# A change to a kernel

A Trainium2 kernel in Tile. Each change is traced through the code before it is run; then its result is given, and at the end why.

## The inputs

From the reference program:

~~~python
kernel_name = 'mk_flamingo_gated_d1_seqx_r2_6b4097'
~~~

The reference program's inputs, by name, type and shape:

~~~text
x: float32 [16, 224, 512]
ctx_768: float32 [16, 750, 384]
mask_BxS2_bk0: bool [16, 750]
g_xattn: float32 [1]
g_ffn: float32 [1]
L0_xattn_W_q: float32 [512, 512]
L0_xattn_W_k: float32 [384, 512]
L0_xattn_W_v: float32 [384, 512]
L0_xattn_W_o: float32 [512, 512]
L0_xattn_b_o: float32 [512]
L0_ffn_w1: float32 [2048, 512]
L0_ffn_b1: float32 [2048]
L0_ffn_w2: float32 [512, 2048]
L0_ffn_b2: float32 [512]
~~~

## The kernel

This version passes the check below. Parts that the changes do not touch are left out, as marked.

~~~python
from contextlib import ExitStack
import concourse.bass as bass
import concourse.tile as tile
from concourse import mybir
from concourse.masks import make_identity
from concourse._compat import with_exitstack
F32 = mybir.dt.float32
BF16 = mybir.dt.bfloat16
AF = mybir.ActivationFunctionType
ALU = mybir.AluOpType
AX = mybir.AxisListType
HEADS = 8
DH = 64
EPS = 1e-5
FMAX = 3.4028234663852886e38
RND = 12582912.0
GROUP = 4
CAPS = (192,) * 8 + (128,) * 8
F8 = mybir.dt.float8e4
def order_batches(ctx, tc, sh, mask, x, context):
    nc = tc.nc
    P = 128
    B, J = mask.shape
    S = x.shape[1]
    NJ = 6
    TJ = J // NJ
    const = sh.const
    sel = ctx.enter_context(tc.tile_pool(name="sel", bufs=1))
    ps = ctx.enter_context(tc.tile_pool(name="ps_sel", bufs=1, space=bass.MemoryType.PSUM))
    m8 = sel.tile([B, J], mask.dtype, name="m8")
    nc.sync.dma_start(m8, mask)
    m = sel.tile([B, J], BF16, name="m")
    def numbers(tile, pattern, base, step):
        nc.gpsimd.iota(
            tile, pattern=pattern, base=base, channel_multiplier=step, allow_small_or_imprecise_dtypes=True
        )
    number = sel.tile([B, 1], F32, name="number")
    numbers(number, [[0, 1]], 0, 1)
    across = sel.tile([B, B], F32, name="across")
    numbers(across, [[1, B]], 0, 0)
    number_of = sel.tile([B, P], F32, name="number_of")
    numbers(number_of, [[0, P]], 0, 1)
    spread_no = sel.tile([P, 4, 8], F32, name="spread_no")
    start = sel.tile([P, B], F32, name="start")
    numbers(start, [[-S, B]], 0, 0)
    at = sel.tile([P, 4, 8], F32, name="at_token")
    numbers(at, [[7 * P, 4], [P, 8]], 0, 1)
    def spread(dst, src, first, second):
        by4 = src.rearrange("p (g s) -> p g s", s=4)
        first.tensor_copy(
            dst.rearrange("p g (s two) -> p g s two", two=2), by4.unsqueeze(3).to_broadcast([P, 4, 4, 2])
        )
        first.tensor_copy(dst[96:128, :, 1:2], by4[96:128, :, 1:2])
        first.tensor_copy(dst[64:128, :, 3:4], by4[64:128, :, 2:3])
        second.tensor_copy(dst[32:64, :, 5:6], by4[32:64, :, 3:4])
        second.tensor_copy(dst[64:128, :, 5:6], by4[64:128, :, 3:4])
    spread(spread_no, start, nc.gpsimd, nc.gpsimd)
    nc.gpsimd.tensor_tensor(at, at, spread_no, ALU.add)
    tri = sel.tile([TJ, TJ], BF16, name="tri")
# ... lines 60 to 63 left out
    sh.one = one = const.tile([TJ, TJ], BF16, name="one")
    nc.gpsimd.memset(one, 1.0)
    cap = sel.tile([1, B], F32, name="cap")
    nc.gpsimd.memset(cap[:, :8], CAPS[0] + 0.5)
    nc.gpsimd.memset(cap[:, 8:], CAPS[8] + 0.5)
    kept = sel.tile([B, 1], F32, name="kept_of")
    nc.vector.tensor_reduce(kept, m8, AX.X, ALU.add)
    nc.gpsimd.tensor_copy(m, m8)
    key = sel.tile([B, 1], F32, name="key")
    nc.vector.scalar_tensor_tensor(key, kept, float(B), number, ALU.mult, ALU.add)
    diag = sel.tile([B, B], F32, name="diag")
    nc.vector.tensor_scalar(diag, sh.ident[:B, :B], key, None, ALU.mult)
    pk = ps.tile([B, B], F32, name="pk")
    nc.tensor.matmul(pk, lhsT=sh.ones[:B, :B], rhs=diag, start=True, stop=True)
    above = sel.tile([B, B], F32, name="above")
    nc.vector.tensor_scalar(above, pk, key, None, ALU.is_gt)
    rank = sel.tile([B, 1], F32, name="rank")
    nc.vector.tensor_reduce(rank, above, AX.X, ALU.add)
    perm = sel.tile([B, B], F32, name="perm")
    nc.vector.tensor_scalar(perm, across, rank, None, ALU.is_equal)
    kept_bc = sel.tile([B, P], F32, name="kept_bc")
    nc.vector.tensor_scalar(kept_bc, sh.ones[:B, :], kept, None, ALU.mult)
    perm16 = sel.tile([B, B], BF16, name="perm16")
    nc.gpsimd.tensor_copy(perm16, perm)
    po = ps.tile([P, 2, B], F32, name="po")
    nc.tensor.matmul(po[:, 0, :], lhsT=kept_bc, rhs=perm, start=True, stop=True)
    nc.tensor.matmul(po[:, 1, :], lhsT=number_of, rhs=perm, start=True, stop=True)
    pm = ps.tile([P, NJ, B], F32, name="pm")
    for n in range(NJ):
        nc.tensor.matmul(pm[:TJ, n, :], lhsT=m[:, n * TJ : (n + 1) * TJ], rhs=perm16, start=True, stop=True)
    mT = sel.tile([TJ, NJ, B], BF16, name="mT")
    nc.scalar.copy(mT, pm[:TJ])
    pc = ps.tile([P, NJ, B], F32, name="pc")
    nc.tensor.matmul(pc[:TJ], lhsT=tri, rhs=mT, start=True, stop=False)
    for k in range(1, NJ):
        nc.tensor.matmul(pc[:TJ, k:, :], lhsT=one, rhs=mT[:, : NJ - k, :], start=False, stop=(k == NJ - 1))
    sh.upto = const.tile([TJ, NJ, B], F32, name="upto")
    nc.scalar.copy(sh.upto, pc[:TJ])
    sh.slots = const.tile([P, 2, B], F32, name="slots")
    nc.vector.tensor_copy(sh.slots, po)
    odd = sel.tile([1, 2, B], F32, name="odd")
    nc.vector.tensor_tensor(odd[:, 0, :], sh.slots[0:1, 0, :], cap, ALU.is_gt)
    nc.vector.tensor_scalar(odd[:, 1, :], sh.slots[0:1, 0, :], 0.5, None, ALU.is_lt)
    odds = sel.tile([1, 1], F32, name="odds")
    nc.vector.tensor_reduce(odds, odd, AX.XY, ALU.add)
    n_odd = const.tile([1, 1], mybir.dt.int32, name="n_odd")
    nc.vector.tensor_copy(n_odd, odds)
    where = sel.tile([P, 4, 8], F32, name="where")
    spread(where, sh.slots[:, 1, :], nc.vector, nc.gpsimd)
    sh.token = const.tile([P, 4, 8], mybir.dt.int32, name="token")
# ... lines 114 to 121 left out
    sh.n_odd = nc.values_load(n_odd[0:1, 0:1], min_val=0, max_val=2 * B)
# ... lines 123 to 125 left out
def flamingo_gated_kernel(
# ... lines 127 to 135 left out
    w_v: bass.AP,
    w_o: bass.AP,
    b_o: bass.AP,
    w1: bass.AP,
# ... lines 140 to 143 left out
):
    nc = tc.nc
    P = 128
    D = x.shape[2]
    C = context.shape[2]
    FF = w1.shape[0]
    ND, NC, NF = D // P, C // P, FF // P
    sh = Shared()
    sh.FF, sh.D = FF, D
    sh.const = const = ctx.enter_context(tc.tile_pool(name="const", bufs=1))
    sh.w1_dram, sh.w2_dram = w1, w2
    sh.ident = const.tile([P, P], F32, name="ident")
    sh.ident16 = const.tile([P, P], BF16, name="ident16")
    sh.ones = const.tile([P, P], F32, name="ones")
    sh.mhalf = const.tile([P, 2], F32, name="mhalf")
    sh.wk = const.tile([P, NC, D], F32, name="wk_sb")
    sh.wv = const.tile([P, NC, D], F32, name="wv_sb")
    sh.wq = const.tile([P, ND, D], F32, name="wq_sb")
    sh.wo = const.tile([P, ND, D], F32, name="wo_sb")
    sh.w1T = const.tile([P, ND, FF], F8, name="w1T")
    sh.w2T = const.tile([P, NF, D], F8, name="w2T")
    sh.bo = const.tile([P, D], F32, name="bo_bc")
    sh.b1 = const.tile([P, FF], F32, name="b1_bc")
    sh.b2 = const.tile([P, D], F32, name="b2_bc")
    sh.tgates = const.tile([P, 2], F32, name="tgates")
    gates = const.tile([P, 2], F32, name="gates")
    nc.gpsimd.memset(sh.ones, 1.0)
    make_identity(nc, sh.ident)
    with ExitStack() as stage:
        order_batches(stage, tc, sh, mask, x, context)
    nc.vector.tensor_copy(sh.ident16, sh.ident)
    nc.gpsimd.memset(sh.mhalf, -0.5)
    nc.sync.dma_start(sh.wq, w_q.rearrange("(c p) i -> p c i", p=P))
    nc.sync.dma_start(sh.wk, w_k.rearrange("(c p) i -> p c i", p=P))
    nc.sync.dma_start(sh.wv, w_v.rearrange("(c p) i -> p c i", p=P))
    nc.sync.dma_start(gates[:, 0:1], g_xattn.partition_broadcast(P))
    nc.sync.dma_start(gates[:, 1:2], g_ffn.partition_broadcast(P))
    nc.scalar.activation(sh.tgates, gates, AF.Tanh)
    def late_loads():
        nc.sync.dma_start(sh.bo, b_o.partition_broadcast(P))
        nc.sync.dma_start(sh.b2, b2.partition_broadcast(P))
        nc.sync.dma_start(sh.wo, w_o.rearrange("(c p) i -> p c i", p=P))
        nc.sync.dma_start(sh.b1, b1.partition_broadcast(P))
    with tc.If(sh.n_odd == 0) as few:
        with ExitStack() as stage:
            compact_path(stage, tc, sh, x, context, out, late_loads)
    with few.Else():
        with ExitStack() as stage:
            late_loads()
            dense_path(stage, tc, sh, x, context, mask, out)
def ternary_weights(tc, sh, gen, evict):
    nc = tc.nc
    P = 128
    FF, D = sh.FF, sh.D
    w1, w2, w1T, w2T, ones, ident16, const = sh.w1_dram, sh.w2_dram, sh.w1T, sh.w2T, sh.ones, sh.ident16, sh.const
    inv_sw = []
    with tc.tile_pool(name="prep", bufs=2) as prep:
        NPC = 4
        W = FF * D // P // NPC
        for wi, wsrc in enumerate((w1, w2)):
            raws = []
            sums = const.tile([P, NPC], F32, name=f"wsums_{wi}")
            for k in range(NPC):
                raw = prep.tile([P, W], F32, tag="raw", name=f"raw_{wi}_{k}", bufs=6)
                rows = wsrc.shape[0] // NPC
                nc.sync.dma_start(
                    raw.rearrange("p (a d) -> p a d", d=wsrc.shape[1]),
                    wsrc[k * rows : (k + 1) * rows, :].rearrange("(a p) d -> p a d", p=P),
                )
                nc.vector.tensor_reduce(
                    sums[:, k : k + 1], raw, AX.X, ALU.add, apply_absolute_value=True
                )
                raws.append(raw)
            tot = const.tile([P, 1], F32, name=f"wtot_{wi}")
            nc.vector.tensor_reduce(tot, sums, AX.X, ALU.add)
            pt = gen([P, 1], F32, f"wtotp_{wi}")
            nc.tensor.matmul(pt, lhsT=ones, rhs=tot, start=True, stop=True)
            mean = const.tile([P, 1], F32, name=f"wmean_{wi}")
            nc.vector.tensor_scalar(mean, pt, 1.0 / (FF * D), 1e-5, ALU.mult, ALU.max)
            sw = const.tile([P, 1], F32, name=f"sw_{wi}")
            nc.vector.reciprocal(sw, mean)
            isw = const.tile([P, 1], F32, name=f"isw_{wi}")
            nc.vector.reciprocal(isw, sw)
            inv_sw.append(isw)
            for k in range(NPC):
                raw = raws[k]
                nc.vector.tensor_scalar(raw, raw, sw, -1.0, ALU.mult, ALU.max)
                nc.vector.tensor_scalar(raw, raw, 1.0, RND, ALU.min, ALU.add)
                wq16 = prep.tile([P, W], BF16, tag="wq16", name=f"wq16_{wi}_{k}")
                nc.scalar.activation(wq16, raw, AF.Copy, bias=-RND)
                if wi == 0:
                    for half in range(2):
                        pt = gen([P, 2, 4, P], BF16, f"w1p_{k}_{half}")
                        for dd in range(2):
                            for a in range(4):
                                at = a * D + (2 * half + dd) * P
                                nc.tensor.transpose(pt[:, dd, a, :], wq16[:, at : at + P], ident16)
                        evict(
                            w1T[:, 2 * half : 2 * half + 2, k * 4 * P : (k + 1) * 4 * P],
                            pt.rearrange("p d a f -> p d (a f)"),
                        )
                else:
                    for half in range(2):
                        pt = gen([P, 8, P], BF16, f"w2p_{k}_{half}")
                        for f in range(8):
                            at = (8 * half + f) * P
                            nc.tensor.transpose(pt[:, f, :], wq16[:, at : at + P], ident16)
                        evict(w2T[:, 8 * half : 8 * half + 8, k * P : (k + 1) * P], pt)
    return inv_sw
def dense_path(ctx, tc, sh, x, context, mask, out):
    nc = tc.nc
    P = 128
    B, S, D = x.shape
    _, J, C = context.shape
    FF = sh.FF
    NQ = 2
    TQ = S // NQ
    NJ = 6
    TJ = J // NJ
    JH = J // 2
    ND = D // P
    NC = C // P
    NF = FF // P
    NP = HEADS // 2
    NB = 512
    ident, ident16, mhalf = sh.ident, sh.ident16, sh.mhalf
    wk_sb, wv_sb, wq_sb, wo_sb, w1T, w2T = sh.wk, sh.wv, sh.wq, sh.wo, sh.w1T, sh.w2T
    bo_bc, b1_bc, b2_bc, tgates = sh.bo, sh.b1, sh.b2, sh.tgates
    bo_bc, b1_bc, b2_bc, tgates = bo_bc[:TQ], b1_bc[:TQ], b2_bc[:TQ], tgates[:TQ]
    pa = ctx.enter_context(tc.tile_pool(name="pa", bufs=1))
    ps_sim = ctx.enter_context(tc.tile_pool(name="ps_sim", bufs=2, space=bass.MemoryType.PSUM))
    ps_gen = ctx.enter_context(tc.tile_pool(name="ps_gen", bufs=3, space=bass.MemoryType.PSUM))
    ps_av = ctx.enter_context(tc.tile_pool(name="ps_av", bufs=1, space=bass.MemoryType.PSUM))
    turn = [0]
    def evict(dst, src):
        turn[0] += 1
        kind = {"saturate": False} if dst.dtype == F8 else {}
        if turn[0] % 2:
            nc.vector.tensor_copy(dst, src, **kind)
        else:
            nc.scalar.copy(dst, src, **kind)
    def gen(shape, dtype, name):
        return ps_gen.tile(shape, dtype, tag="gen", name=name)
    def load_context(b):
        ctx_sb = pa.tile([TJ, NJ, C], F32, tag="ctx", name=f"ctx_{b}")
        nc.sync.dma_start(ctx_sb, context[b].rearrange("(n p) c -> p n c", p=TJ))
        return ctx_sb
    ctx0 = load_context(0)
    live = {}
    def steps_context(b, ctx_sb=None):
        st = live.setdefault(b, {})
        def load():
            st["ctx"] = ctx_sb if ctx_sb is not None else load_context(b)
            st["ctxT"] = pa.tile([P, NC, J], F32, tag="ctxT", name=f"ctxT_{b}")
            st["kT"] = pa.tile([P, NP, J], F32, tag="kv", name=f"kT_{b}", bufs=3)
        def trans(c, h):
            pt = gen([P, JH], F32, f"ctxp_{b}_{c}_{h}")
            for n in range(3):
                nc.tensor.transpose(
                    pt[:, n * TJ : (n + 1) * TJ],
                    st["ctx"][:, 3 * h + n, c * P : (c + 1) * P],
                    ident[:TJ, :TJ],
                )
            evict(st["ctxT"][:, c, h * JH : (h + 1) * JH], pt)
        def keys(p, h):
            pk = gen([P, JH], F32, f"kp_{b}_{p}_{h}")
            for c in range(NC):
                nc.tensor.matmul(
                    pk,
                    lhsT=wk_sb[:, c, p * P : (p + 1) * P],
                    rhs=st["ctxT"][:, c, h * JH : (h + 1) * JH],
                    start=(c == 0),
                    stop=(c == NC - 1),
                )
            evict(st["kT"][:, p, h * JH : (h + 1) * JH], pk)
        steps = [load]
        steps += [lambda c=c, h=h: trans(c, h) for h in range(2) for c in range(NC)]
        steps += [lambda p=p, h=h: keys(p, h) for p in range(NP) for h in range(2)]
        return steps
    def values(b):
        st = live[b]
        v_sb = pa.tile([TJ, NJ, D], F32, tag="kv", name=f"v_{b}", bufs=3)
        for n in range(NJ):
            pv = gen([TJ, D], F32, f"vp_{b}_{n}")
            for c in range(NC):
                nc.tensor.matmul(
                    pv,
                    lhsT=st["ctxT"][:, c, n * TJ : (n + 1) * TJ],
                    rhs=wv_sb[:, c, :],
                    start=(c == 0),
                    stop=(c == NC - 1),
                )
            evict(v_sb[:, n, :], pv)
        st["v"] = v_sb
    for step in steps_context(0, ctx0):
        step()
    values(0)
    inv_sw = ternary_weights(tc, sh, gen, evict)
    pb = ctx.enter_context(tc.tile_pool(name="pb", bufs=1))
    def small(name, n=1):
        return pb.tile([TQ, n], F32, tag=f"s{n}", name=name, bufs=24 if n == 1 else 4)
    def rsqrt_into(dst, src, scale):
        nc.gpsimd.tensor_scalar(dst, src, scale, EPS, ALU.mult, ALU.add)
        nc.gpsimd.tensor_tensor(dst, dst, mhalf[:TQ, 0:1], ALU.pow)
    def layernorm(dst, src, name):
        stats = small(f"bs_{name}", 6)
        nc.vector.bn_stats(stats, src)
        mv = small(f"mv_{name}", 2)
        nc.vector.bn_aggr(mv, stats)
        rstd = small(f"rs_{name}")
        rsqrt_into(rstd, mv[:, 1:2], 1.0)
        nc.vector.tensor_scalar(dst, src, mv[:, 0:1], rstd, ALU.subtract, ALU.mult)
    def row(name):
        return pb.tile([TQ, D], F32, tag="row", name=name, bufs=4)
    def steps_query(b):
        st = live.setdefault(b, {})
        def load():
            st["y"] = []
            for q in range(NQ):
                y = pb.tile([TQ, D], F32, tag="y", name=f"y_{b}_{q}", bufs=2 * GROUP + 2)
                nc.sync.dma_start(y, x[b, q * TQ : (q + 1) * TQ, :])
                st["y"].append(y)
            mb = pb.tile([TQ, J], F32, tag="mask", name=f"mask_{b}", bufs=2)
            nc.gpsimd.dma_start(mb, mask[b].partition_broadcast(TQ))
            nc.gpsimd.tensor_scalar(mb, mb, -1.0, FMAX, ALU.add, ALU.mult)
            st["mask"] = mb
            st["qT"] = pb.tile([P, NP, S], F32, tag="qT", name=f"qT_{b}", bufs=2)
            st["xn"] = []
        def norm(q):
            xn = row(f"xn_{b}_{q}")
            layernorm(xn, st["y"][q], f"x_{b}_{q}")
            st["xn"].append(xn)
        def trans(q):
            if q == 0:
                st["xnT"] = pb.tile([P, ND, S], F32, tag="xnT", name=f"xnT_{b}", bufs=1)
            pt = gen([P, ND, TQ], F32, f"xnp_{b}_{q}")
            for d in range(ND):
                nc.tensor.transpose(
                    pt[:, d, :], st["xn"][q][:, d * P : (d + 1) * P], ident[:TQ, :TQ]
                )
            evict(st["xnT"][:, :, q * TQ : (q + 1) * TQ], pt)
        def query(p):
            pq = gen([P, S], F32, f"qp_{b}_{p}")
            for d in range(ND):
                nc.tensor.matmul(
                    pq,
                    lhsT=wq_sb[:, d, p * P : (p + 1) * P],
                    rhs=st["xnT"][:, d, :],
                    start=(d == 0),
                    stop=(d == ND - 1),
                )
            nc.scalar.mul(st["qT"][:, p, :], pq, DH**-0.5)
        steps = [load]
        steps += [lambda q=q: norm(q) for q in range(NQ)]
        steps += [lambda q=q: trans(q) for q in range(NQ)]
        steps += [lambda p=p: query(p) for p in range(NP)]
        return steps
    def scores(b, q, p):
        st = live[b]
        sims = [
            ps_sim.tile([TQ, 2, NB], F32, tag="sim", name=f"sim_{b}_{q}_{p}_{j}") for j in range(2)
        ]
        for h in range(2):
            for j in range(2):
                nc.tensor.matmul(
                    sims[j][:, h, :JH],
                    lhsT=st["qT"][j * DH : (j + 1) * DH, p, q * TQ : (q + 1) * TQ],
                    rhs=st["kT"][j * DH : (j + 1) * DH, p, h * JH : (h + 1) * JH],
                    start=True,
                    stop=True,
                )
        if p == 0:
            st["sum", q] = pb.tile([TQ, HEADS], F32, tag="sum", name=f"sum_{b}_{q}", bufs=3)
        probs = []
        for j in range(2):
            pr = pb.tile([TQ, J], F32, tag="p", name=f"p_{b}_{q}_{p}_{j}", bufs=4)
            nmax = small(f"nm_{b}_{q}_{p}_{j}")
            nc.vector.tensor_tensor_reduce(
                out=pr.rearrange("t (h k) -> t h k", h=2),
                in0=sims[j][:, :, :JH],
                in1=st["mask"].rearrange("t (h k) -> t h k", h=2),
                scale=-1.0,
                scalar=FMAX,
                op0=ALU.add,
                op1=ALU.min,
                accum_out=nmax,
            )
            h = 2 * p + j
            nc.scalar.activation(
                pr, pr, AF.Exp, bias=nmax, scale=-1.0, accum_out=st["sum", q][:, h : h + 1]
            )
            probs.append(pr)
        return probs
    def weighted(b, q, p, probs):
        st = live[b]
        pT = []
        for g in range(3):
# ... lines 441 to 446 left out
            t = pb.tile([TJ, 4, TQ], F32, tag="pT", name=f"pT_{b}_{q}_{p}_{g}", bufs=4)
            evict(t, pt)
            pT.append(t)
        if p == 0:
            st["av", q] = ps_av.tile([TQ, D], F32, tag="av", name=f"av_{b}_{q}")
# ... lines 452 to 462 left out
        if p == NP - 1:
            rec = pb.tile([TQ, HEADS], F32, tag="sum", name=f"rec_{b}_{q}", bufs=3)
# ... lines 465 to 473 left out
    def project(b, q):
        st = live[b]
# ... lines 476 to 480 left out
        xoT = pb.tile([P, ND, TQ], F32, tag="pT", name=f"xoT_{b}_{q}", bufs=4)
# ... lines 482 to 506 left out
    def ffn_norm(b, q):
        nm = f"{b}_{q}"
        f = {}
        xn = row(f"fx_{nm}")
        layernorm(xn, live[b]["y"][q], f"f_{nm}")
        xq = pb.tile([TQ, D], BF16, tag="xq", name=f"xq_{nm}", bufs=2)
        r, sa, f["c1"] = quant_scales(xn, small(f"ss1_{nm}"), xq, D, inv_sw[0], f"1_{nm}")
        nc.vector.tensor_scalar(xn, xn, r, sa, ALU.mult, ALU.mult)
        nc.vector.tensor_scalar(xq, xn, RND, -RND, ALU.add, ALU.add)
        f["xq"] = xq
        return f
    def ffn_up(b, q, f):
# ... lines 519 to 522 left out
        xqT = pb.tile([P, ND, TQ], BF16, tag="xqT", name=f"xqT_{nm}", bufs=2)
        evict(xqT, pt)
        h = pa.tile([TQ, FF], F32, tag="kv", name=f"h_{nm}", bufs=3)
        for g in range(FF // (2 * NB)):
            ph = ps_sim.tile([TQ, 2, NB], F32, tag="sim", name=f"hp_{nm}_{g}")
            for i in range(2):
                at = (2 * g + i) * NB
                for d in range(ND):
# ... lines 531 to 536 left out
                    )
            cols = slice(2 * g * NB, 2 * (g + 1) * NB)
            nc.vector.scalar_tensor_tensor(
                h[:, cols], ph.rearrange("t i n -> t (i n)"), f["c1"], b1_bc[:, cols], ALU.mult, ALU.add
            )
        nc.scalar.activation(h, h, AF.Gelu)
        hq = pb.tile([TQ, FF], BF16, tag="hq", name=f"hq_{nm}", bufs=2)
# ... lines 544 to 548 left out
    def ffn_down(b, q, f):
        nm = f"{b}_{q}"
        hqT = pb.tile([P, NF, TQ], BF16, tag="hqT", name=f"hqT_{nm}", bufs=1)
        for g in range(NF // 8):
            pt = gen([P, 8, TQ], BF16, f"hqp_{nm}_{g}")
            for i in range(8):
                at = (8 * g + i) * P
                nc.tensor.transpose(pt[:, i, :], f["hq"][:, at : at + P], ident16[:TQ, :TQ])
            evict(hqT[:, 8 * g : 8 * g + 8, :], pt)
        po = gen([TQ, D], F32, f"fp_{nm}")
        for k in range(NF):
# ... lines 560 to 564 left out
        nc.vector.scalar_tensor_tensor(o, o, tgates[:, 1:2], live[b]["y"][q], ALU.mult, ALU.add)
        nc.sync.dma_start(out[b, q * TQ : (q + 1) * TQ, :], o)
    for step in steps_query(0):
        step()
    NU = NQ * NP
    for g0 in range(0, B, GROUP):
        batches = range(g0, g0 + GROUP)
        units = [(b, q, p) for b in batches for q in range(NQ) for p in range(NP)]
        probs = scores(*units[0])
        todo = []
        late = []
        for i, (b, q, p) in enumerate(units):
            if q == 0 and p == 0:
                if "v" not in live[b]:
                    values(b)
                todo = steps_context(b + 1) + steps_query(b + 1) if b + 1 < B else []
            u = q * NP + p
            n = -(-len(todo) // (NU - u))
            for step in todo[:n]:
                step()
            todo = todo[n:]
            after = scores(*units[i + 1]) if i + 1 < len(units) else None
            while late:
                project(*late.pop())
            weighted(b, q, p, probs)
            if p == NP - 1:
                late.append((b, q))
            probs = after
        while late:
            project(*late.pop())
        tiles = [(b, q) for b in batches for q in range(NQ)]
# ... lines 596 to 605 left out
def compact_path(ctx, tc, sh, x, context, out, late_loads):
    nc = tc.nc
    P = 128
    B, S, D = x.shape
    _, J, C = context.shape
    FF = sh.FF
    NQ = 2
    TQ = S // NQ
    NJ = 6
    TJ = J // NJ
    ND = D // P
    NC = C // P
    NF = FF // P
    NP = HEADS // 2
    NB = 512
    NTOK = B * S // P
    RING = 4 * S
# ... lines 623 to 626 left out
    pa = ctx.enter_context(tc.tile_pool(name="pa", bufs=1))
    ps_sim = ctx.enter_context(tc.tile_pool(name="ps_sim", bufs=2, space=bass.MemoryType.PSUM))
    ps_gen = ctx.enter_context(tc.tile_pool(name="ps_gen", bufs=4, space=bass.MemoryType.PSUM))
    load = {"v": 0.0, "s": 0.0}
    def evict(dst, src, cols):
        kind = {"saturate": False} if dst.dtype == F8 else {}
        v, s = 80 + 1.2 * cols, 90 + 1.0 * cols
        if load["v"] + v <= load["s"] + s:
            load["v"] += v
            nc.vector.tensor_copy(dst, src, **kind)
        else:
            load["s"] += s
            nc.scalar.copy(dst, src, **kind)
    def gen(shape, dtype, name):
        return ps_gen.tile(shape, dtype, tag="gen", name=name)
    def wide(shape, dtype, name):
        return ps_sim.tile(shape, dtype, tag="sim", name=name)
    def numbers(tile, pattern, base, step):
        nc.gpsimd.iota(
            tile, pattern=pattern, base=base, channel_multiplier=step, allow_small_or_imprecise_dtypes=True
        )
    def pow_half(dst):
        nc.gpsimd.tensor_tensor(dst, dst, sh.mhalf[:, : dst.shape[1]], ALU.pow)
    def small(name, n=2):
        return pa.tile([P, n], F32, tag=f"s{n}", name=name, bufs=24 if n == 2 else 6)
    def token(t):
        return sh.token[:, t // 7, t % 7 : t % 7 + 1]
    x_rows = x.rearrange("b s d -> (b s) d")
    out_rows = out.rearrange("b s d -> (b s) d")
    def fetch_x(dst, t):
        nc.gpsimd.indirect_dma_start(
            out=dst,
            out_offset=None,
            in_=x_rows,
            in_offset=bass.IndirectOffsetOnAxis(ap=token(t), axis=0),
            bounds_check=B * S - 1,
            oob_is_err=False,
        )
    place = pa.tile([P, 256], BF16, name="place")
    numbers(place[:, :192], [[1, 192]], 0, 0)
    numbers(place[:, 192:], [[1, 64]], 128, 0)
    place_f = pa.tile([TQ, 320], BF16, name="place_f")
    numbers(place_f[:, :192], [[1, 192]], 0, 0)
    numbers(place_f[:, 192:], [[1, P]], 0, 0)
    first = pa.tile([P, B], F32, name="first")
# ... lines 672 to 674 left out
    def select(s):
        st = live[s]
        nt = 2 if CAPS[s] > P else 1
        ind = pa.tile([TJ, NJ, 256], BF16, tag="ind", name=f"ind_{s}", bufs=1)
        for n in range(NJ):
# ... lines 680 to 693 left out
        keys = pa.tile([P, 2], I32, tag="keys", name=f"keys_{s}", bufs=3)
        nc.vector.tensor_scalar(
            keys[:, :nt], pi[:, :nt], float(J - 1), first[:, s : s + 1], ALU.min, ALU.add
        )
        st["keys"] = keys
        mb = pa.tile([TQ, 320], F32, tag="mask", name=f"mask_{s}", bufs=1)
        nm = 320 if nt > 1 else P
        nc.vector.tensor_scalar(
            mb[:, :nm], place_f[:, :nm], sh.slots[:TQ, 0, s : s + 1], -FMAX, ALU.is_ge, ALU.mult
        )
        st["mask"] = mb
    def gather(s):
        st = live[s]
        nt = 2 if CAPS[s] > P else 1
        kept = pa.tile([P, 2, C], F32, tag="ctx", name=f"ctx_{s}", bufs=2)
        for t in range(nt):
            nc.gpsimd.indirect_dma_start(
                out=kept[:, t, :],
                out_offset=None,
                in_=kctx,
                in_offset=bass.IndirectOffsetOnAxis(ap=st["keys"][:, t : t + 1], axis=0),
                bounds_check=B * J - 1,
                oob_is_err=False,
            )
        st["ctx"] = kept
    v_rest = []
    for i in range(2):
        t = pa.tile([P, NP, 2, DH], F32, name=f"v_rest_{i}")
        nc.gpsimd.memset(t, 0.0)
        v_rest.append(t)
    def context_pieces(s):
        st = live[s]
        cap = CAPS[s]
        nt = 2 if cap > P else 1
        def trans(c0, c1):
            if c0 == 0:
                st["ctxT"] = pa.tile([P, NC, 256], F32, tag="ctxT", name=f"ctxT_{s}", bufs=1)
                st["kT"] = pa.tile([P, NP, 320], F32, tag="kT", name=f"kT_{s}", bufs=2)
                st["v"] = pa.tile([P, D], F32, tag="v", name=f"v_{s}", bufs=2)
            pt = gen([P, c1 - c0, nt * P], F32, f"ctxp_{s}_{c0}")
            for c in range(c0, c1):
                for t in range(nt):
                    nc.tensor.transpose(
                        pt[:, c - c0, t * P : (t + 1) * P], st["ctx"][:, t, c * P : (c + 1) * P], ident
                    )
            evict(st["ctxT"][:, c0:c1, : nt * P], pt, (c1 - c0) * nt * P)
        def keys(p0):
            pk = gen([P, 2, cap], F32, f"kp_{s}_{p0}")
            for p in (p0, p0 + 1):
                for c in range(NC):
                    nc.tensor.matmul(
                        pk[:, p - p0, :],
                        lhsT=sh.wk[:, c, p * P : (p + 1) * P],
                        rhs=st["ctxT"][:, c, :cap],
                        start=(c == 0),
                        stop=(c == NC - 1),
                    )
            evict(st["kT"][:, p0 : p0 + 2, :cap], pk, 2 * cap)
            if cap > P:
                evict(st["kT"][DH:, p0 : p0 + 2, 192:], pk[DH:, :, :P], 2 * P)
        def values(t):
            pv = gen([P, D], F32, f"vp_{s}_{t}")
            for c in range(NC):
                nc.tensor.matmul(
                    pv,
                    lhsT=st["ctxT"][:, c, t * P : (t + 1) * P],
                    rhs=sh.wv[:, c, :],
                    start=(c == 0),
                    stop=(c == NC - 1),
                )
            if t == 0:
                evict(st["v"], pv, D)
            else:
                st["v_rest"] = v_rest[s % 2]
                by = pv.rearrange("p (i j d) -> p i j d", j=2, d=DH)
                for j in range(2):
                    rows = slice(j * DH, (j + 1) * DH)
                    evict(st["v_rest"][rows, :, j, :], by[rows, :, j, :], D // 2)
        pieces = [(0.5 * nt, lambda: trans(0, 2)), (0.3 * nt, lambda: trans(2, 3))]
        pieces += [(0.01 * cap, lambda p=p: keys(p)) for p in (0, 2)]
        pieces += [(2.6, lambda t=t: values(t)) for t in range(nt)]
        return pieces
    normed = {}
    def fetch(i):
        xp = pa.tile([P, 2, D], F32, tag="x", name=f"x_{i}", bufs=3)
        for k in range(2):
            fetch_x(xp[:, k, :], 2 * i + k)
        normed[i] = xp
    def norm(i, ks=(0, 1)):
        xp = normed[i]
        name = f"x{i}_{ks[0]}"
        part = slice(ks[0], ks[-1] + 1)
        mv = small(f"mv_{name}", 4).rearrange("p (k n) -> p k n", k=2)
        for k in ks:
            st = small(f"bs_{name}_{k}", 6)
            nc.vector.bn_stats(st, xp[:, k, :])
# ... lines 790 to 800 left out
    def slot_xnT(s):
        if "xnT" not in live[s]:
            live[s]["xnT"] = pa.tile([P, ND, S], F32, tag="xnT", name=f"xnT_{s}", bufs=2)
        return live[s]["xnT"]
    def turn(t):
# ... lines 806 to 809 left out
        while a < (t + 1) * P:
            s = a // S
            b = min((t + 1) * P, (s + 1) * S)
            evict(
                slot_xnT(s)[:, :, a - s * S : b - s * S],
                pt[:, :, a - t * P : b - t * P],
# ... lines 816 to 818 left out
    def query_pieces(s):
        st = live[s]
        def query(p):
            if p == 0:
                st["qT"] = pa.tile([P, NP, S], F32, tag="qT", name=f"qT_{s}", bufs=2)
            pq = gen([P, 2, S], F32, f"qp_{s}_{p}")
            for i in range(2):
                for d in range(ND):
# ... lines 827 to 832 left out
                    )
            evict(st["qT"][:, p : p + 2, :], pq, 2 * S)
        pieces = [(0.4, lambda t=t: turn(t)) for t in tiles_of(s)]
        pieces += [(3.0, lambda p=p: query(p)) for p in (0, 2)]
        return pieces
    def tiles_of(s):
        return range(-(-s * S // P), -(-(s + 1) * S // P))
    def norm_pieces(s):
        pieces = []
        for t in tiles_of(s):
            if t % 2 == 0:
                pieces.append((0.0, lambda t=t: norm(t // 2)))
                if t // 2 + 2 < NTOK // 2:
                    pieces.append((0.0, lambda t=t: fetch(t // 2 + 2)))
        return pieces
    UNITS = [(q, u) for u in range(2) for q in range(NQ)]
    def scores(s, n):
        st = live[s]
        cap = CAPS[s]
        q, u = UNITS[n]
        sim = wide([TQ, 2, 2, 256], F32, f"sim_{s}_{n}")
        begin = P if cap > P else 0
        for i in range(2):
            p = 2 * u + i
            for j in range(2):
                nc.tensor.matmul(
                    sim[:, j, i, :cap],
                    lhsT=st["qT"][j * DH : (j + 1) * DH, p, q * TQ : (q + 1) * TQ],
                    rhs=st["kT"][j * DH : (j + 1) * DH, p, j * begin : j * begin + cap],
                    start=True,
                    stop=True,
                )
        probs = pa.tile([TQ, 4, 192], F32, tag="p", name=f"p_{s}_{n}", bufs=3)
        total = small(f"sum_{s}_{n}", 4)
        for i in range(2):
            for j in range(2):
                h = 2 * i + j
                nmax = pa.tile([TQ, 1], F32, tag="nm", name=f"nm_{s}_{n}_{h}", bufs=12)
                nc.vector.tensor_tensor_reduce(
                    out=probs[:, h, :cap],
                    in0=sim[:, j, i, :cap],
                    in1=st["mask"][:, j * begin : j * begin + cap],
                    scale=-(DH**-0.5),
                    scalar=FMAX,
                    op0=ALU.add,
                    op1=ALU.min,
                    accum_out=nmax,
                )
                nc.scalar.activation(
                    probs[:, h, :cap],
                    probs[:, h, :cap],
                    AF.Exp,
                    bias=nmax,
                    scale=-1.0,
                    accum_out=total[:TQ, h : h + 1],
                )
        rec = small(f"rec_{s}_{n}", 4)
        nc.vector.reciprocal(rec[:TQ], total[:TQ])
        nc.gpsimd.tensor_tensor(
            probs[:, :, :cap],
            probs[:, :, :cap],
            rec[:TQ].unsqueeze(2).to_broadcast([TQ, 4, cap]),
            ALU.mult,
        )
        load["v"] += 4 * (150 + 1.05 * cap + 83) + 150
        load["s"] += 4 * (250 + 0.96 * cap + 187)
        st["p", n] = probs
    def turn_probs(s, n):
        st = live[s]
        q, u = UNITS[n]
        cols = slice(q * TQ, (q + 1) * TQ)
        probs = st.pop(("p", n))
        if n == 0:
            st["pT"] = pa.tile([P, 12, S], F32, tag="pT", name=f"pT_{s}", bufs=1)
        pt = gen([P, 4, TQ], F32, f"ptp_{s}_{n}")
        for h in range(4):
            c = CAPS[s] - P if h % 2 else 0
            nc.tensor.transpose(pt[:, h, :], probs[:, h, c : c + P], ident[:TQ, :TQ])
        evict(st["pT"][:, 4 * u : 4 * u + 4, cols], pt, 4 * TQ)
        if CAPS[s] > P:
            pt = gen([P, 2, TQ], F32, f"ptr_{s}_{n}")
            for i in range(2):
                c = 2 * i * 192 + P
                nc.tensor.transpose(
                    pt[:, i, :], probs.rearrange("t h k -> t (h k)")[:, c : c + P], ident[:TQ, :TQ]
                )
            evict(st["pT"][:, 8 + 2 * u : 10 + 2 * u, cols], pt, 2 * TQ)
    xoT = pa.tile([P, NP, RING], F32, name="xoT")
    def weighted(s):
        st = live[s]
        rest = CAPS[s] > P
        av = wide([P, 2, NB], F32, f"av_{s}")
        by = av[:, :, : 2 * S].rearrange("p a (i q) -> p a i q", i=2)
        for a in range(2):
            for i in range(2):
                p = 2 * a + i
                for j in range(2):
                    nc.tensor.matmul(
                        by[j * DH : (j + 1) * DH, a, i, :],
                        lhsT=st["v"][:, (2 * p + j) * DH : (2 * p + j + 1) * DH],
                        rhs=st["pT"][:, 2 * p + j, :],
                        start=(i == 0),
                        stop=(not rest and i == 1),
                    )
        if rest:
            for a in range(2):
                for i in range(2):
                    p = 2 * a + i
                    nc.tensor.matmul(
                        by[:, a, i, :],
                        lhsT=st["v_rest"][:, p].rearrange("p j d -> p (j d)"),
                        rhs=st["pT"][:, 8 + p, :],
                        start=False,
                        stop=(i == 1),
                    )
        at = (s % 4) * S
        for a in range(2):
            evict(xoT[:, 2 * a : 2 * a + 2, at : at + S], by[:, a], 2 * S)
    def attention_pieces(s):
        a = 4.0 if CAPS[s] > P else 2.6
        t = 0.8 if CAPS[s] > P else 0.5
        c = 1.4 if CAPS[s] > P else 1.0
        def both(n):
            scores(s, n)
            scores(s, n + 1)
        def wait():
            pass
        pieces = [(3.0, wait)]
        pieces += [(t, lambda n=n: turn_probs(s, n)) for n in (0, 1)]
        pieces += [(c, lambda: both(2)), (3.0, wait)]
        pieces += [(t, lambda n=n: turn_probs(s, n)) for n in (2, 3)]
        pieces += [(1.0, wait), (a, lambda: weighted(s))]
        return pieces
    pairs = {}
    late = {}
    def residual(i):
        f = pairs[i] = {}
        f["y"] = y = late["rows"].tile([P, 2, D], F32, tag="y", name=f"y_{i}", bufs=3)
        for k in range(2):
            fetch_x(y[:, k, :], 2 * i + k)
        for k in range(2):
            nc.gpsimd.tensor_tensor(y[:, k, :], y[:, k, :], sh.bo, ALU.add)
    def project(i, k):
        y = pairs[i]["y"]
        at = (2 * i + k) * P % RING
        po = gen([P, D], F32, f"op_{i}_{k}")
        for d in range(ND):
            nc.tensor.matmul(
                po, lhsT=xoT[:, d, at : at + P], rhs=sh.wo[:, d, :], start=(d == 0), stop=(d == ND - 1)
            )
        nc.vector.scalar_tensor_tensor(y[:, k, :], po, sh.tgates[:, 0:1], y[:, k, :], ALU.mult, ALU.add)
        load["v"] += 700
    def quantiser(amax, part, least, name):
        k = small(f"k_{name}")
        nc.vector.tensor_scalar(k[:, part], amax[:, part], least, 1.0 / 127.0, ALU.max, ALU.mult)
        nc.vector.reciprocal(k[:, part], k[:, part])
        load["v"] += 300
        return k
    def unquantiser(amax, r, part, isw, name):
        c = small(f"c_{name}")
        nc.gpsimd.tensor_tensor(c[:, part], amax[:, part], r[:, part], ALU.mult)
        nc.gpsimd.tensor_scalar(c[:, part], c[:, part], 1e-5, None, ALU.max)
        nc.gpsimd.tensor_scalar(c[:, part], c[:, part], isw, None, ALU.mult)
        return c
    def normalise(i, ks=(0, 1)):
        f = pairs[i]
        y = f["y"]
        name = f"{i}_{ks[0]}"
        part = slice(ks[0], ks[-1] + 1)
        mv = small(f"mv_y{name}", 4).rearrange("p (k n) -> p k n", k=2)
        if ks[0] == 0:
            f["fx"] = late["rows"].tile([P, 2, D], F32, tag="hq", name=f"fx_{i}", bufs=3)
            f["xq"] = pa.tile([P, 2, D], BF16, tag="xq", name=f"xq_{i}", bufs=2)
            f["xqT"] = pa.tile([P, 2 * ND, P], BF16, tag="xq", name=f"xqT_{i}", bufs=2)
# ... lines 1007 to 1012 left out
        amax = small(f"a1_{name}")
        nc.vector.tensor_reduce(amax[:, part], fx[:, part, :], AX.X, ALU.max, apply_absolute_value=True)
        scale = quantiser(amax, part, 1e-5 * EPS, f"1_{name}")
        for k in ks:
            nc.vector.tensor_scalar(xq.bitcast(I16)[:, k, :], fx[:, k, :], scale[:, k : k + 1], None, ALU.mult)
        nc.vector.tensor_copy(xq[:, part, :], xq.bitcast(I16)[:, part, :])
        nc.sync.dma_start_transpose(
            out=xqT[:, ks[0] * ND : (ks[-1] + 1) * ND, :], in_=xq[:, part, :].rearrange("p n d -> p (n d)")
        )
# ... lines 1022 to 1029 left out
    def up(i, k, g):
        f = pairs[i]
        if g == 0:
            f["h", k] = pa.tile([P, FF], F32, tag="h", name=f"h_{i}_{k}", bufs=2)
        h = f["h", k]
        ph = wide([P, 2, NB], F32, f"hp_{i}_{k}_{g}")
        for n in range(2):
            at = (2 * g + n) * NB
            for d in range(ND):
# ... lines 1039 to 1044 left out
                )
        cols = slice(2 * g * NB, 2 * (g + 1) * NB)
        nc.vector.scalar_tensor_tensor(
            h[:, cols], ph.rearrange("t i n -> t (i n)"), f["c1", k], sh.b1[:, cols], ALU.mult, ALU.add
        )
        load["v"] += 1280
    def gelu(i, ks=(0, 1)):
        f = pairs[i]
        name = f"{i}_{ks[0]}"
        part = slice(ks[0], ks[-1] + 1)
        ss = small(f"ss_{name}")
        amax = small(f"a2_{name}")
        for k in ks:
            nc.scalar.activation(f["h", k], f["h", k], AF.Gelu)
        for k in ks:
            h = f["h", k]
            nc.vector.tensor_reduce(amax[:, k : k + 1], h, AX.X, ALU.max, apply_absolute_value=True)
            scale = quantiser(amax, slice(k, k + 1), 1e-5 * EPS**0.5, f"2_{i}_{k}")
            hq = late["rows"].tile([P, FF], BF16, tag="hq", name=f"hq_{i}_{k}", bufs=3)
            nc.vector.tensor_scalar(hq.bitcast(I16), h, scale[:, k : k + 1], None, ALU.mult)
            nc.vector.tensor_copy(hq, hq.bitcast(I16))
            f["hqT", k] = hqT = late["rows"].tile([P, NF, P], BF16, tag="hqT", name=f"hqT_{i}_{k}", bufs=2)
            nc.sync.dma_start_transpose(out=hqT, in_=hq)
        for k in ks:
            sq = late["rows"].tile([P, FF], BF16, tag="hq", name=f"sq_{i}_{k}", bufs=3)
# ... lines 1070 to 1078 left out
    def down(i, k):
# ... lines 1080 to 1088 left out
        nc.gpsimd.indirect_dma_start(
# ... lines 1090 to 1093 left out
            bounds_check=B * S - 1,
            oob_is_err=False,
        )
    NPAIR = NTOK // 2
    def up_pieces(i):
        p = [(1.8, lambda k=k, g=g: up(i, k, g)) for k in range(2) for g in range(2)]
        return p + [(0.0, lambda: gelu(i))]
    def down_pieces(i):
        return [(3.5, lambda k=k: down(i, k)) for k in range(2)]
    def project_pieces(i):
        p = [(3.5, lambda k=k: project(i, k)) for k in range(2)]
        return p + [(0.0, lambda: normalise(i))]
    W = 1024
    NPC = FF * D // P // W
    sh.isw = [None, None]
    raws = {}
    weight_sums = []
    def load_weights(wi, c):
        raws[wi, c] = raw = late["raw"].tile([P, W], F32, tag="raw", name=f"raw_{wi}_{c}", bufs=NPC)
        if wi == 0 and c == 0:
            nc.scalar.copy(raw[0:1, 0:1], live[0]["ctx"][0:1, 0, 0:1])
        if wi == 0:
            nc.sync.dma_start(
                raw.rearrange("p (a d) -> p a d", d=D),
                sh.w1_dram[c * 2 * P : (c + 1) * 2 * P, :].rearrange("(a p) d -> p a d", p=P),
            )
        else:
            at = c % 2 * W
            nc.sync.dma_start(raw, sh.w2_dram[c // 2 * P : (c // 2 + 1) * P, at : at + W])
    def sum_weights(wi, c):
        if c == 0:
            weight_sums.append(pa.tile([P, NPC], F32, name=f"wsums_{wi}"))
        if c == 1:
            late["junk"] = pa.tile([P, FF], F32, tag="h", name=f"junk_{wi}", bufs=2)
        raw = raws[wi, c]
        if c % 2 == 0:
            nc.vector.tensor_reduce(
                weight_sums[wi][:, c : c + 1], raw, AX.X, ALU.add, apply_absolute_value=True
            )
        else:
            nc.scalar.activation(late["junk"][:, :W], raw, AF.Abs, accum_out=weight_sums[wi][:, c : c + 1])
    weight_scale = [None, None]
    def scale_weights(wi):
        tot = small(f"wtot_{wi}")
        nc.vector.tensor_reduce(tot[:, 0:1], weight_sums[wi], AX.X, ALU.add)
        pt = gen([P, 1], F32, f"wtotp_{wi}")
        nc.tensor.matmul(pt, lhsT=sh.ones, rhs=tot[:, 0:1], start=True, stop=True)
        mean = small(f"wmean_{wi}")
        nc.vector.tensor_scalar(mean[:, 0:1], pt, 1.0 / (FF * D), 1e-5, ALU.mult, ALU.max)
        sw = pa.tile([P, 1], F32, name=f"sw_{wi}")
        nc.vector.reciprocal(sw, mean[:, 0:1])
        isw = pa.tile([P, 1], F32, name=f"isw_{wi}")
        nc.vector.reciprocal(isw, sw)
        if wi == 0:
            nc.vector.tensor_scalar(isw, isw, 1.0 / 127.0, None, ALU.mult)
        else:
            nc.vector.tensor_scalar(isw, isw, sh.tgates[:, 1:2], 1.0 / 127.0, ALU.mult, ALU.mult)
        weight_scale[wi] = sw
        sh.isw[wi] = isw
    quantised = {}
    def round_weights(wi, c):
        raw = raws.pop((wi, c))
        quantised[wi, c] = w16 = pa.tile([P, W], BF16, tag="xq", name=f"w16_{wi}_{c}", bufs=2)
        nc.vector.tensor_scalar(raw, raw, weight_scale[wi], 1.0, ALU.mult, ALU.min)
        nc.vector.tensor_scalar(w16.bitcast(I16), raw, -1.0, None, ALU.max)
        nc.vector.tensor_copy(w16, w16.bitcast(I16))
        load["v"] += 1700
    def turn_weights(wi, c):
        w16 = quantised.pop((wi, c))
        pt = gen([P, 8, P], BF16, f"wp_{wi}_{c}")
        if wi == 0:
            for d in range(ND):
                for a in range(2):
                    at = a * D + d * P
                    nc.tensor.transpose(pt[:, 2 * d + a, :], w16[:, at : at + P], ident16)
            evict(w1T[:, :, c * 2 * P : (c + 1) * 2 * P], pt.rearrange("p (d a) f -> p d (a f)", d=ND), 8 * P)
        else:
            for f in range(8):
                nc.tensor.transpose(pt[:, f, :], w16[:, f * P : (f + 1) * P], ident16)
            f = c % 2 * 8
            evict(w2T[:, f : f + 8, c // 2 * P : (c // 2 + 1) * P], pt, 8 * P)
    def weight_pieces(wi):
        p = []
        if wi == 1:
            p += [(0.0, lambda c=c: load_weights(wi, c)) for c in range(NPC)]
        p += [(0.4, lambda c=c: sum_weights(wi, c)) for c in range(NPC)]
        p += [(0.1, lambda: scale_weights(wi))]
        for c in range(NPC + 1):
            if c < NPC:
                p += [(0.0, lambda c=c: round_weights(wi, c))]
            if c > 0:
                p += [(0.6, lambda c=c: turn_weights(wi, c - 1))]
        return p
    def merge(*streams):
# ... lines 1188 to 1190 left out
        pos = [0] * len(streams)
        while True:
            left = [n for n in range(len(streams)) if pos[n] < len(streams[n])]
            if not left:
# ... lines 1195 to 1200 left out
    def weave(a, b):
        outl = []
        ia = ib = 0
        while ia < len(a) or ib < len(b):
            if ib >= len(b) or (ia < len(a) and ia * len(b) <= ib * len(a)):
                outl.append(a[ia])
                ia += 1
            else:
                outl.append(b[ib])
                ib += 1
        return outl
    fetch(0)
    select(0)
    gather(0)
    norm(0, (0,))
    norm(0, (1,))
    fetch(1)
    select(1)
    gather(1)
    for piece in query_pieces(0) + context_pieces(0):
        piece[1]()
    fetch(2)
    for _, piece in norm_pieces(1):
        piece()
    select(2)
    late["stage"] = ExitStack()
    late["raw"] = late["stage"].enter_context(tc.tile_pool(name="raw", bufs=1))
    for c in range(NPC):
        load_weights(0, c)
    late_loads()
    scores(0, 0)
    scores(0, 1)
    begun = 0
    for s in range(B):
        other = norm_pieces(s + 2) if s + 2 < B else []
        if s + 2 < B:
            other.append((0.0, lambda s=s: gather(s + 2)))
        if s + 3 < B:
            other.append((0.0, lambda s=s: select(s + 3)))
        if s + 1 < B:
            other += weave(context_pieces(s + 1), query_pieces(s + 1))
        flow = []
        if s < 2:
            flow = weight_pieces(s)
        elif 256 * (begun + 1) <= S * s:
            if begun == 0:
                nc.gpsimd.tensor_scalar(sh.bo, sh.bo, sh.tgates[:, 0:1], None, ALU.mult)
                nc.gpsimd.tensor_scalar(sh.b2, sh.b2, sh.tgates[:, 1:2], None, ALU.mult)
            i = begun
            begun += 1
            flow.append((0.0, lambda i=i: residual(i)))
            flow += project_pieces(i)
            if i >= 2:
# ... lines 1254 to 1257 left out
        if s == 1:
            late["stage"].close()
            late["rows"] = ctx.enter_context(tc.tile_pool(name="rows", bufs=1))
# ... lines 1261 to 1263 left out
    while begun < NPAIR + 2:
# ... lines 1265 to 1267 left out
        if i < NPAIR:
            a.append((0.0, lambda i=i: residual(i)))
            a += project_pieces(i)
        b = down_pieces(i - 2) if i - 2 < NPAIR else []
        c = up_pieces(i - 1) if i - 1 < NPAIR else []
        for _, piece in a + weave(c, b):
            piece()
_INS = [
# ... lines 1276 to 1279 left out
_OUTS = [((16, 224, 512), "float32")]
def kernel(**inputs):
# ... lines 1282 to 1285 left out
    from concourse.bass_utils import run_bass_kernel_spmd as _run
    nc = _bacc.Bacc("TRN2", target_bir_lowering=False, num_devices=1)
    arrays, args = {}, []
    for name in _INS:
        a = _np.ascontiguousarray(inputs[name])
        arrays[f"in_{name}_dram"] = a
        args.append(nc.dram_tensor(f"in_{name}_dram", a.shape, _mybir.dt.from_np(a.dtype), kind="ExternalInput").ap())
    for i, (shape, dtype) in enumerate(_OUTS):
        dt = _mybir.dt.from_np(_np.dtype(dtype))
        args.append(nc.dram_tensor(f"out_{i}_dram", shape, dt, kind="ExternalOutput").ap())
# ... lines 1296 to 1301 left out
~~~

## The check

Each version is built for the chip and then run in the instruction-level simulator with its race detector on. The run must end, and the outputs must be finite and agree with the reference within bounds. A version can fail by a data race, a semaphore race, a deadlock, NaN or inf, wrong values, a read of memory that it has not written, or a refusal by the build. The simulator fills memory that was never written with NaN and refuses most reads of bytes that still belong to an earlier tile. Tile gives a tile its slot at its first write; tiles of one tag take their slots in the order in which the code first writes them, while other ready work may be reordered; a deadlock over slots is found when the kernel is built. The race detector takes semaphore waits and drains, with what follows from them, as order. Queue order serves between TensorE's matmuls and transposes, except in the row-tile case below; on another engine it does not order a compute instruction's write after an earlier compute instruction's read, whatever the distance. It also counts as data races, when nothing orders them, two engines on one PSUM bank and 32-partition quadrant, reads included; two matmuls from different row tiles of one tiling mode into one bank and quadrant; and two Pool instructions in which different Q7 cores both read or both write the same 16 partitions, the cores being counted from each operand's start partition. A wait on an engine's compute instruction covers its earlier compute instructions. Most reads of SBUF or PSUM bytes last written under another tensor's name are refused, padding included.

## Change 1, to the kernel above

~~~diff
--- before.py
+++ after.py
@@ -179,17 +179,24 @@
     nc.sync.dma_start(gates[:, 0:1], g_xattn.partition_broadcast(P))
     nc.sync.dma_start(gates[:, 1:2], g_ffn.partition_broadcast(P))
     nc.scalar.activation(sh.tgates, gates, AF.Tanh)
-    def late_loads():
+    def late_loads(crossed):
         nc.sync.dma_start(sh.bo, b_o.partition_broadcast(P))
         nc.sync.dma_start(sh.b2, b2.partition_broadcast(P))
-        nc.sync.dma_start(sh.wo, w_o.rearrange("(c p) i -> p c i", p=P))
+        by = w_o.rearrange("(c p) i -> p c i", p=P)
+        if crossed:
+            h = P // 2
+            nc.sync.dma_start(sh.wo[:, 0:2, :], by[:, 0:2, :])
+            nc.sync.dma_start(sh.wo[:h, 2:4, :], by[h:, 2:4, :])
+            nc.sync.dma_start(sh.wo[h:, 2:4, :], by[:h, 2:4, :])
+        else:
+            nc.sync.dma_start(sh.wo, by)
         nc.sync.dma_start(sh.b1, b1.partition_broadcast(P))
     with tc.If(sh.n_odd == 0) as few:
         with ExitStack() as stage:
             compact_path(stage, tc, sh, x, context, out, late_loads)
     with few.Else():
         with ExitStack() as stage:
-            late_loads()
+            late_loads(False)
             dense_path(stage, tc, sh, x, context, mask, out)
 def ternary_weights(tc, sh, gen, evict):
     nc = tc.nc
@@ -716,11 +723,6 @@
                 oob_is_err=False,
             )
         st["ctx"] = kept
-    v_rest = []
-    for i in range(2):
-        t = pa.tile([P, NP, 2, DH], F32, name=f"v_rest_{i}")
-        nc.gpsimd.memset(t, 0.0)
-        v_rest.append(t)
     def context_pieces(s):
         st = live[s]
         cap = CAPS[s]
@@ -764,11 +766,11 @@
             if t == 0:
                 evict(st["v"], pv, D)
             else:
-                st["v_rest"] = v_rest[s % 2]
+                st["v_rest"] = pa.tile([P, NP, DH], F32, tag="v_rest", name=f"v_rest_{s}", bufs=2)
                 by = pv.rearrange("p (i j d) -> p i j d", j=2, d=DH)
                 for j in range(2):
                     rows = slice(j * DH, (j + 1) * DH)
-                    evict(st["v_rest"][rows, :, j, :], by[rows, :, j, :], D // 2)
+                    evict(st["v_rest"][rows], by[rows, :, j, :], D // 2)
         pieces = [(0.5 * nt, lambda: trans(0, 2)), (0.3 * nt, lambda: trans(2, 3))]
         pieces += [(0.01 * cap, lambda p=p: keys(p)) for p in (0, 2)]
         pieces += [(2.6, lambda t=t: values(t)) for t in range(nt)]
@@ -927,24 +929,28 @@
             for i in range(2):
                 p = 2 * a + i
                 for j in range(2):
+                    rows = slice((a ^ j) * DH, ((a ^ j) + 1) * DH)
                     nc.tensor.matmul(
-                        by[j * DH : (j + 1) * DH, a, i, :],
+                        by[rows, a, i, :],
                         lhsT=st["v"][:, (2 * p + j) * DH : (2 * p + j + 1) * DH],
                         rhs=st["pT"][:, 2 * p + j, :],
                         start=(i == 0),
                         stop=(not rest and i == 1),
                     )
         if rest:
-            for a in range(2):
-                for i in range(2):
+            for i in range(2):
+                for a in range(2):
                     p = 2 * a + i
-                    nc.tensor.matmul(
-                        by[:, a, i, :],
-                        lhsT=st["v_rest"][:, p].rearrange("p j d -> p (j d)"),
-                        rhs=st["pT"][:, 8 + p, :],
-                        start=False,
-                        stop=(i == 1),
-                    )
+                    for j in range(2):
+                        keys = slice(j * DH, (j + 1) * DH)
+                        rows = slice((a ^ j) * DH, ((a ^ j) + 1) * DH)
+                        nc.tensor.matmul(
+                            by[rows, a, i, :],
+                            lhsT=st["v_rest"][keys, p, :],
+                            rhs=st["pT"][keys, 8 + p, :],
+                            start=False,
+                            stop=(i == 1),
+                        )
         at = (s % 4) * S
         for a in range(2):
             evict(xoT[:, 2 * a : 2 * a + 2, at : at + S], by[:, a], 2 * S)
@@ -1227,7 +1233,7 @@
     late["raw"] = late["stage"].enter_context(tc.tile_pool(name="raw", bufs=1))
     for c in range(NPC):
         load_weights(0, c)
-    late_loads()
+    late_loads(True)
     scores(0, 0)
     scores(0, 1)
     begun = 0
~~~

### Trace

1. The diff, hunk by hunk.
- Hunk 1: `late_loads` gains `crossed`; when true, `sh.wo` [128, 4, 512] is loaded by three sync DMAs, chunks 2:4 with partition halves swapped. The dense branch passes False.
- Hunk 2: the two zeroed `v_rest_{i}` tiles [128, 4, 2, 64] and their GpSimd memsets go.
- Hunk 3: `v_rest` becomes a tile of tag "v_rest", [128, 4, 64], bufs=2, written per half by `evict`.
- Hunk 4: in `weighted`, output rows in PSUM tile `av` become `(a ^ j) * DH`; each K=128 rest matmul becomes two K=64 matmuls; loop order i, a, j.
- Hunk 5: `late_loads(True)` in the compact path.

2. Shapes. S=224, D=512, P=128, NP=4, DH=64. `av` is [128, 2, 512] fp32: 2 KiB per `a`, so a=0 is one bank and a=1 the next. `by[:, a, i, :]` is columns 0..223 (i=0) or 224..447 (i=1) of bank a. `rest` holds for s=0..7 (cap 192).

3. Do the crossed loads cover `sh.wo` once? Chunks 0:2 on all partitions, chunks 2:4 on partitions 0..63 from rows 64..127, and on 64..127 from rows 0..63. The three destinations are disjoint and complete. Partitions come from dim 0 on the SBUF side, dtypes match, so sync DMA is legal. All three write under the name `wo_sb`, and Tile makes the readers wait.

4. Does the crossing match `xoT`? `evict(xoT[:, 2a:2a+2, ...], by[:, a])` puts pair p=2a+i in chunk p. For a=0, head j sits on rows j*64; for a=1 (chunks 2, 3) head j sits on rows (1^j)*64. `project` contracts `xoT[:, d, ...]` with `sh.wo[:, d, :]`; for d=2, partition 0 holds head 5, feature 0, which is inner index 2*128+64, and `sh.wo[0, 2]` holds `by[64, 2]`, row 320 of `w_o`. They agree. The dense `project` is partly left out; it gets the uncrossed load.

5. Is `v_rest` fully written before it is read? In `values(1)`, j=0 writes rows 0..63 from `by[0:64, :, 0, :]` and j=1 writes rows 64..127 from `by[64:128, :, 1, :]`, each [64, 4, 64]. Together that is the whole tile, so no zero fill is needed. The two evicts may land on VectorE and ScalarE reading one bank of `pv`, but on quadrants 0-1 and 2-3, which the check does not count. The removed memsets had only these evicts and the old matmuls waiting on them.

6. Slots of "v_rest": tile s+1 is written during trip s, in which tile s is read by `weighted(s)`. Tile s+1 takes the slot of s-1, whose last reader `weighted(s-1)` belongs to trip s-1. Two slots suffice, on the same schedule as tag "v" with bufs=2; `merge` is partly left out. Space falls from 2 × 2048 B to 2 × 1024 B per partition.

7. Values of the rest matmuls. Before, `v_rest[:, p]` was block-diagonal: keys rows 0..63 fed columns 0..63 (head j=0), rows 64..127 fed columns 64..127 (head j=1). Now `lhsT=st["v_rest"][keys, p, :]` [64, 64] against `rhs=st["pT"][keys, 8 + p, :]` [64, 224] computes the same block and writes it to the rows of head j. Both operands start on the same partition, 0 or 64, and the output starts on 0 or 64, as the Trainium skill's page "TensorE: Matmul & The Clock Gate" requires of tile positions. `pT[:, 8:12]` is written whole by `turn_probs`.

8. Written-bits. In the first loop, bank a, i=0: j=0 and j=1 each carry `start=True` on different halves, clearing only their own two quadrants. At i=1, `start=False` finds clear bits on columns 224..447 and overwrites. The XOR only swaps which half comes first. The rest matmuls then find all bits set on both column ranges and accumulate. For s≥8 the group stops at i=1 with no rest.

9. Row tiles against banks and quadrants. The rest matmuls are 64×64 tiles, row tile 0 for j=0 and row tile 64 for j=1. Issue order:
- i=0, a=0, j=0: row 0, bank 0, partitions 0..63
- i=0, a=0, j=1: row 64, bank 0, partitions 64..127
- i=0, a=1, j=0: row 0, bank 1, partitions 64..127
- i=0, a=1, j=1: row 64, bank 1, partitions 0..63
- i=1 repeats these four on columns 224..447.
Do two different row tiles meet in one bank and quadrant? Bank 0 low: row 0 only. Bank 0 high: row 64 only. Bank 1 high: row 0 only. Bank 1 low: row 64 only. Within one `weighted`, each bank × quadrant has a single row tile of this mode. The check's rule names bank and quadrant together, and the Trainium skill's page "PSUM — Partial Sum Buffer" reports the measured TensorE collision for one bank × quadrant. That page also quotes a vendor sentence worded per bank; under that coarser reading the pairs j=0, j=1 would collide, but the check's wording is the finer one.

10. First-loop matmuls against rest matmuls. The first loop is K=128, M=64; the rest is K=64, M=64. In bank 1 low, a first-loop matmul (a=1, j=1, row position 0) precedes the row-64 rest matmul; bank 0 high is alike. The rule counts different row tiles "of one tiling mode". A 128-row tile and a 64-row tile are different modes, and the 128-row tile spans rows 64..127 too, so queue order between TensorE instructions serves here. What a mode switch does on the array, the Trainium skill does not say.

11. Across tiles of tag "sim" (bufs=2, two banks each). `scores` uses K=64, M=112, with `sim[:, j, i, :cap]` putting row tile j in bank j: another mode from 64×64. Slot reuse is ordered anyway: a `sim` slot is released after the VectorE `tensor_tensor_reduce` reads, which wait on its matmuls, and an `av` slot after both `evict(xoT...)` copies, which wait on the last rest matmul of their bank. The first write to the next tile waits on that release. `av_s` bank 0 low again sees row 0 only, should `av_{s+1}` take the same slot.

12. The two `xoT` evicts read bank 0 and bank 1 whole. The i, a order interleaves banks, so the evict of bank 0 waits for i=1, a=0, j=1 while a=1 matmuls still write bank 1, a different bank.

13. Weighing. Loads, values, bits, slots and space close on printed lines. The riskiest new access is the pair of K=64 matmuls from row tiles 0 and 64 into one bank of `av`; `rows = slice((a ^ j) * DH, ((a ^ j) + 1) * DH)` keeps them on different quadrants for each `a`. The remaining risk is a race report if the detector groups the K=128 and K=64 writes or counts per bank. The forecast is a pass.

Verdict before the run: it passes the check (chance of passing: 77 in 100).

### Result

The version passed the check. It also gave the right result on a Trainium2 chip.

## Why change 1 passed

A near version failed with a data race:

~~~text
PsumBankConflict: PSUM bank conflict (core 0): PE WRITE(av_0_812) and the earlier PE WRITE(av_0_812) both use PSUM bank 0, partitions 64-95, and nothing orders them: the earlier instruction is PE instruction #351 and engine PE is only synchronized with PE instructions through #303. PSUM collision: two Tensor Engine matmuls from different row tiles (stationary operands at SBUF partitions 64 and 0, tiling mode 64x64) write the same PSUM bank quadrant (partitions 64-127 and 64-127) without ordering. The PE array runs different row tiles of one tiling mode concurrently; on trn2 this is NRT error 1004 (PSUM_COLLISION) at 4 or more fp32 columns per matmul and silently wrong sums at 1-2 columns.
[cut]
~~~

From that version to this one:

~~~diff
--- before.py
+++ after.py
@@ -186,7 +186,7 @@
         if crossed:
             h = P // 2
-            nc.sync.dma_start(sh.wo[:, 0::2, :], by[:, 0::2, :])
-            nc.sync.dma_start(sh.wo[:h, 1::2, :], by[h:, 1::2, :])
-            nc.sync.dma_start(sh.wo[h:, 1::2, :], by[:h, 1::2, :])
+            nc.sync.dma_start(sh.wo[:, 0:2, :], by[:, 0:2, :])
+            nc.sync.dma_start(sh.wo[:h, 2:4, :], by[h:, 2:4, :])
+            nc.sync.dma_start(sh.wo[h:, 2:4, :], by[:h, 2:4, :])
         else:
             nc.sync.dma_start(sh.wo, by)
@@ -930,5 +930,5 @@
                 p = 2 * a + i
                 for j in range(2):
-                    rows = slice((i ^ j) * DH, ((i ^ j) + 1) * DH)
+                    rows = slice((a ^ j) * DH, ((a ^ j) + 1) * DH)
                     nc.tensor.matmul(
                         by[rows, a, i, :],
@@ -939,10 +939,10 @@
                     )
         if rest:
-            for a in range(2):
-                for i in range(2):
+            for i in range(2):
+                for a in range(2):
                     p = 2 * a + i
                     for j in range(2):
                         keys = slice(j * DH, (j + 1) * DH)
-                        rows = slice((i ^ j) * DH, ((i ^ j) + 1) * DH)
+                        rows = slice((a ^ j) * DH, ((a ^ j) + 1) * DH)
                         nc.tensor.matmul(
                             by[rows, a, i, :],
~~~

The weak place is the new pair of K=64 matmuls in `weighted`. Slicing `st["v_rest"][keys, p, :]` at partition 0 or 64 puts them on two row tiles of mode 64x64. The deciding rule stands in the check and in the message: different row tiles of one tiling mode may not write one bank and quadrant unordered.

In `by[rows, a, i, :]`, `a` picks the bank and `i` only the columns. With `rows = slice((a ^ j) * DH, ((a ^ j) + 1) * DH)`, each half of a bank belongs to one `j`, so to one row tile. The `0:2` / `2:4` loads of `sh.wo` match that layout.

The near version used `i ^ j`. In bank 0, partitions 64-127 took i=0, j=1 (row tile 64) and next i=1, j=0 (row tile 0), the pair that the message describes. Disjoint columns do not separate them. In the original kernel the rest matmul spanned all 128 rows, so no such pair existed.

The Trainium skill's page "PSUM — Partial Sum Buffer" reports the collision measured per bank × quadrant, as the message does, but also quotes a vendor sentence barring different row tiles from one bank at the same time. This version does share a bank between row tiles. Its chip run gave the right result.

The trace in hindsight. Step 9 decided it, by listing row tile against bank and half. Step 12 overstates: with `by` cut to `2 * S` columns, each `xoT` evict reads 448 of a bank's 512 columns, not the whole bank, though nothing turns on it. Step 13 says that slots close on printed lines, while step 6 needed lines that are left out.

The result settles the doubts of steps 9 and 10 for the detector: it counts per bank and quadrant, and it did not report the K=128 writes against the K=64 writes.

The trace did not see that plain `j * DH` rows would also give each half of a bank one row tile (not run). What keeps the case safe is that the half does not change with `i`.

Step 6 rested on the partly printed `merge`, step 4 on the partly printed dense `project`, and step 10 on an inference about mode switches.

To carry over. When a K=128 matmul is split into K=64 matmuls whose operands start at partitions 0 and 64, list bank, output quadrants and row tile for each, and check that no bank × quadrant receives both row tiles unordered, even on disjoint columns. If the output halves are swapped, check that the swap follows the bank index and that the consumer's weights are swapped alike.
